# A change to a kernel

A Trainium2 kernel in raw Bass for eight cores. Each change is traced through the code before it is run; then its result is given, and at the end why.

## The inputs

From the reference program:

~~~python
kernel_name = 'mk_sandwich_d1_jaxref_1024_ff3187'
def setup_inputs(seed: int = 0):
    np.random.seed(seed)
    _w = jnp.asarray
    def _L0_attn_setup():
        import jax, jax.numpy as jnp
        import numpy as np
        B, S, H, HS, BLK = (4, 4096, 16, 1024, 64)
        D = HS // H
        key = jax.random.key(seed)
        ks = jax.random.split(key, 7)
        s = np.float32(1.0 / np.sqrt(HS))
        return {'hidden_states': jax.random.normal(ks[0], (B, S, HS), jnp.float32), 'Wq': jax.random.normal(ks[1], (HS, HS), jnp.float32) * s, 'bq': jax.random.normal(ks[2], (HS,), jnp.float32) * s, 'Wk': jax.random.normal(ks[3], (HS, HS), jnp.float32) * s, 'bk': jax.random.normal(ks[4], (HS,), jnp.float32) * s, 'Wv': jax.random.normal(ks[5], (HS, HS), jnp.float32) * s, 'bv': jax.random.normal(ks[6], (HS,), jnp.float32) * s}
    _L0_attn_in = _L0_attn_setup()
    def _L0_ffn_setup():
        import jax, jax.numpy as jnp
        import numpy as np
        DIM = 1024
        HIDDEN = 3072
        SCALE = 1.0 / 127.0
        def _dequant(w_int, dtype):
            return w_int.astype(dtype) * jnp.asarray(SCALE, dtype)
        key = jax.random.key(seed)
        k_x, k_g, k_u, k_d = jax.random.split(key, 4)
        x = jax.random.normal(k_x, (4, 2048, DIM), dtype=jnp.float32)
        w_gate = jax.random.randint(k_g, (HIDDEN, DIM), -127, 128, dtype=jnp.int32)
        w_up = jax.random.randint(k_u, (HIDDEN, DIM), -127, 128, dtype=jnp.int32)
        w_down = jax.random.randint(k_d, (DIM, HIDDEN), -127, 128, dtype=jnp.int32)
        return {'x': x, 'w_gate': w_gate, 'w_up': w_up, 'w_down': w_down}
    _L0_ffn_in = _L0_ffn_setup()
    _d = {
        "L0_attn_hidden_states": _L0_attn_in["hidden_states"],
        "L0_attn_Wq": _L0_attn_in["Wq"],
        "L0_attn_bq": _L0_attn_in["bq"],
        "L0_attn_Wk": _L0_attn_in["Wk"],
        "L0_attn_bk": _L0_attn_in["bk"],
        "L0_attn_Wv": _L0_attn_in["Wv"],
        "L0_attn_bv": _L0_attn_in["bv"],
        "L0_ffn_w_gate": _L0_ffn_in["w_gate"],
        "L0_ffn_w_up": _L0_ffn_in["w_up"],
        "L0_ffn_w_down": _L0_ffn_in["w_down"],
    }
    _x0 = _d["L0_attn_hidden_states"]
    _d["L0_attn_hidden_states"] = jax.random.normal(jax.random.fold_in(jax.random.key(seed), 1), (8, 4096, 1024), dtype=_x0.dtype)
    del _x0
    return _d
~~~

## The kernel

This version passes the check below. Parts that the changes do not touch are left out, as marked.

~~~python
import numpy as np
import concourse.bass as bass
import concourse.mybir as mybir
from concourse.bass_utils import run_bass_kernel_spmd
F32 = mybir.dt.float32
BF16 = mybir.dt.bfloat16
I32 = mybir.dt.int32
AF = mybir.ActivationFunctionType
ALU = mybir.AluOpType
S = 4096
DM = 1024
H = 16
FF = 3072
NT = S // 128
NCH = S // 512
NU = 8
NHC = FF // 128
NSLOT = NCH * NU
QSCALE = 0.125
DQ = float(np.float32(1.0 / 127.0))
S2 = DQ * DQ
EPS = 1e-5
VW = H * 65
PW = 4 * 1024
KW = 3 * 512 + 64
WHERE = {(0, 0): (2, 384), (0, 1): (2, 0), (1, 1): (2, 128), (1, 2): (3, 0),
         (2, 2): (3, 128), (2, 3): (3, 256), (3, 3): (3, 384), (3, 4): (2, 256)}
WQKV, MID, KV, PQ, TOP = 0, 49152, 98304, 147456, 172032
SLOTS = [(c, u) for c in range(NCH) for u in range(NU)]
KSEQ = [("h", 0, 0), ("h", 0, 1), ("h", 1, 0), ("h", 1, 1), ("h", 0, 2), ("h", 1, 2),
# ... lines 31 to 34 left out
K_OUT = {(a // 2 if kind == "h" else a, u): i + 1 for i, (kind, a, u) in enumerate(KSEQ)}
V_ORDER = [(0, 0), (1, 0), (2, 0), (0, 1), (1, 1), (2, 1), (3, 0), (3, 1)]
VSEQ = [(0, j, n) for n in range(2) for j in range(4)]
# ... lines 38 to 41 left out
V_OUT = {(4 * c + j, n): i + 1 for i, (c, j, n) in enumerate(VSEQ)}
UNITS = (1, 3, 0, 2)
TILES = [4 * c + j for c in (1, 2, 3, 4, 5, 6, 7, 0) for j in range(4)]
def masked_by(n):
    return 4 * (n + 1) + max(0, n + 1 - (NSLOT - NU))
def stored_by(buffer, count):
    return 16 * ((count - 1 - buffer) // 3 + 1)
class Queue:
    def __init__(self, e):
        self.e, self.seen = e, {}
    def wait_ge(self, sem, value):
        if self.seen.get(id(sem), 0) < value:
            self.e.wait_ge(sem, value)
            self.seen[id(sem)] = value
def build_nc():
    nc = bass.Bass("TRN2", target_bir_lowering=False)
    def dram_in(name, shape, dtype):
        return nc.dram_tensor(name, shape, dtype, kind="ExternalInput").ap()
# ... lines 60 to 69 left out
    out_d = nc.dram_tensor("out", [S, DM], F32, kind="ExternalOutput").ap()
    attn_d = nc.dram_tensor("attn_d", [S, DM], F32, kind="Internal").ap()
    x1_d = nc.dram_tensor("x1_d", [S, DM], F32, kind="Internal").ap()
    wgb_d = nc.dram_tensor("wgb_d", [NHC, 128, 1024], BF16, kind="Internal").ap()
    wub_d = nc.dram_tensor("wub_d", [NHC, 128, 1024], BF16, kind="Internal").ap()
    wdb_d = nc.dram_tensor("wdb_d", [NHC, 128, 1024], BF16, kind="Internal").ap()
    base = (nc.sbuf_base + 31) // 32 * 32
    def at(name, off, cols, dtype):
        return nc.alloc_sbuf_tensor_at(name, [128, cols], dtype, offset=base + off)
# ... lines 79 to 93 left out
    wst = at("wst", TOP, 4 * 1024, F32)
    gacc = at("gacc", TOP + 8192, VW, F32)
    ast = at("ast", TOP + 32768, 3 * 512, F32)
    wg_sb = at("wg_sb", WQKV, NHC * 1024, BF16)
    wu_sb = at("wu_sb", MID, NHC * 1024, BF16)
    wd_sb = at("wd_sb", KV, NHC * 1024, BF16)
    hsw = at("hsw", PQ, NHC * 512, BF16)
    x2T = at("x2T", TOP, 2 * 4096, BF16)
    xx = at("xx", TOP + 16384, 2 * DM, F32)
    attn = at("attn", TOP + 24576, DM, F32)
    xn2 = at("xn2", TOP + 28672, DM, BF16)
    sgb = at("sgb", TOP + 30720, 2 * 512, BF16)
    x1r = at("x1r", TOP + 34816, DM, F32)
    ident = at("ident_sb", TOP + 38912, 128, BF16)
    small = at("small", TOP + 39168, 184, F32)
    bqs, bk = small[:, 0:8], small[:, 8:16]
    mhalf = small[:, 16:17]
    st4 = small[:, 160:184]
    rzs = [small[:, 17 + i * 8:25 + i * 8] for i in range(3)]
    def st_(k):
        return small[:, 49 + k * 12:61 + k * 12]
    def mv_(k):
        return small[:, 109 + k * 2:111 + k * 2]
    def sc_(k, i):
        return small[:, 119 + k * 4 + i:120 + k * 4 + i]
    ps = nc.alloc_psum_tensor("ps", [128, 8 * 512], F32)
    rot, pc, psS = ps[:, 0:1024], ps[:, 1024:2048], ps[:, 2048:4096]
    gp, upp, yp = ps[:, 0:1024], ps[:, 1024:2048], ps[:, 2048:4096]
    def x_at(t):
        if t in (3, 4, 5):
            return (xx[:, 0:DM], xx[:, DM:2 * DM], attn[:])[t - 3]
        return xst[:, (t % 3) * DM:(t % 3 + 1) * DM]
    def xn_at(t):
        return xn[:, (t % 2) * DM:(t % 2 + 1) * DM]
    def xT_tile(t):
        return xTs[t // 4 % 3].rearrange("p (d k) -> p d k", d=8)[
            :, :, t % 4 * 128:(t % 4 + 1) * 128]
    def xT_bank(t):
        return psS[:, (t % 4) * 512:(t % 4 + 1) * 512].bitcast(BF16)
    def xT_sl(c, dc, lo, w):
        return xTs[c % 3][:, dc * 512 + lo:dc * 512 + lo + w]
    def rot_at(b):
        return rot[:, b * 512:(b + 1) * 512]
    def v_slot(t):
        return 10 if t == 0 else (t - 1) % 10
    def q_buf(c, u):
        o = (c * NU + u) % 2 * 512
        return qb[:, o:o + 512]
# ... lines 142 to 147 left out
    def v_tile(t, u, h):
        o = v_slot(t) * VW + (2 * u + h) * 65
        return v_sb[:, o:o + 65]
    def p_unit(c, u, i):
        o = (c * NU + u) % 2 * PW + i * 1024
        return pb[:, o:o + 1024].rearrange("p (h e) -> p h e", h=2)
    def s_bank(i):
        buf = 1 if i in (3, 2) else 0
        return psS[:, buf * 1024:(buf + 1) * 1024]
# ... lines 157 to 168 left out
    def span_of(c, i):
        return (128, 384) if i == 2 and c == 0 else (0, 512)
    w_stage = [wst[:, i * 1024:(i + 1) * 1024] for i in range(4)] + [xx[:, 0:DM], xx[:, DM:]]
    def wq_place(u):
        return u - 2 if u >= 6 else u % 4
    def xx_at(i):
        return xx[:, (i % 2) * DM:(i % 2 + 1) * DM]
    def x2T_at(n):
        return x2T[:, (n % 2) * 4096:(n % 2 + 1) * 4096]
    def ys_at(i):
        return yp[:, (i % 2) * 1024:(i % 2 + 1) * 1024]
    def half2(g):
        return slice((g % 2) * 512, (g % 2 + 1) * 512)
    def as_at(i, w):
        return ast[:, i % 3 * 512:i % 3 * 512 + w]
    def last_parts():
        ys = ys_at(NT - 1)
        return [(ys[:, 0:512], 0), (ys[:, 512:768], 512), (gp[:, 0:256], 768)]
    def sem(name):
        return nc.alloc_semaphore(name)
# ... lines 189 to 200 left out
    s_gate, s_silu, s_up, s_h = sem("s_gate"), sem("s_silu"), sem("s_up"), sem("s_h")
    s_y, s_var4, s_rstd4, s_ybias = sem("s_y"), sem("s_var4"), sem("s_rstd4"), sem("s_ybias")
    s_yn, s_yf, s_ylast = sem("s_yn"), sem("s_yf"), sem("s_ylast")
# ... lines 204 to 210 left out
    d_at, d_xx = sem("d_at"), [sem("d_xx%d" % i) for i in range(2)]
    d_x1 = [sem("d_x1%d" % i) for i in range(2)]
    d_x2T = [sem("d_x2T%d" % i) for i in range(4)]
    d_wg = [sem("d_wg%d" % i) for i in range(NHC // 2)]
    d_wd = [sem("d_wd%d" % i) for i in range(NHC // 2)]
    d_xr, d_out, d_end = sem("d_xr"), sem("d_out"), sem("d_end")
    def x_count(t):
        return 16 if t < 6 else 16 * (t // 3)
    def x_sem(t):
        return d_x[t if t < 6 else t % 3]
    def x1_count(i):
        return 16 * (i // 2 + 1)
    def wait_xT(q, t):
        if t < 8:
            q.wait_ge(s_xT, t + 1)
        else:
            q.wait_ge(d_xt[t % 4], 16 * (t // 4 - 1))
    def wk_staged(q, u):
        q.wait_ge(d_ws[u % 4], 16 * (u // 4 + 1))
    def wv_staged(q, i):
        q.wait_ge(d_ws[i % 4], 16 * (i // 4 + 3))
    def wq_staged(q, u):
        if u >= 6:
            q.wait_ge(d_ws[u - 2], 16)
        else:
            q.wait_ge(d_ws[u % 4], 16 * (u // 4 + 5))
    def tensor_program():
        te, q = nc.tensor, Queue(nc.tensor)
# ... lines 239 to 247 left out
        def transposes(t):
            q.wait_ge(s_xn, t + 1)
            q.wait_ge(s_ident, 1)
            if t >= 4:
                q.wait_ge(s_xT, t - 3)
            bank = xT_bank(t)
            for d in range(8):
                mm = te.transpose(bank[:, d * 128:(d + 1) * 128],
                                  xn_at(t)[:, d * 128:(d + 1) * 128], ident[:])
            mm.then_inc(s_tp, 1)
# ... lines 258 to 262 left out
        def k_half(p, u):
            c, h = p // 2, p % 2
            groups[1] += 1
            bank = rot_bank(s_k, groups[1])
            wk_wait(u)
            wait_xT(q, 2 * p)
            wait_xT(q, 2 * p + 1)
            for dc in range(8):
                mm = te.matmul(bank[:, 0:256], wk_sb[:, u * 1024 + dc * 128:u * 1024 + (dc + 1) * 128],
                               xT_sl(c, dc, h * 256, 256), start=(dc == 0), stop=(dc == 7))
            mm.then_inc(s_kmm, 1)
# ... lines 274 to 333 left out
        def pv(n):
            c, u = SLOTS[n]
            if n:
                q.wait_ge(s_ctx, n)
            q.wait_ge(s_p, 4 * n + 4)
            q.wait_ge(s_mask, masked_by(n))
            q.wait_ge(s_v, max(V_OUT[t, u // 4] for t in range(4 * c, 4 * c + 5)))
            j0 = 1 if c == 0 else 0
            for h in (0, 1):
# ... lines 343 to 350 left out
                for j in range(4):
                    mm = te.matmul(pc[:, h * 512 + 260:h * 512 + 325],
                                   p_unit(c, u, 0)[:, h, j * 128:(j + 1) * 128],
                                   v_tile(4 * c + 1 + j, u, h), start=(j == 0), stop=(j == 3))
            mm.then_inc(s_pv, 1)
        def gate(g):
            n, hc = g // NHC, g % NHC
            if g < 2:
                q.wait_ge(*free[g])
            else:
                q.wait_ge(s_silu, g - 1)
            for j in range(4):
                q.wait_ge(d_x2T[j], 16 * (n + 1))
            q.wait_ge(d_wg[hc // 2], 32)
            for dc in range(8):
                mm = te.matmul(gp[:, half2(g)], wg_sb[:, hc * 1024 + dc * 128:hc * 1024 + (dc + 1) * 128],
                               x2T_at(n)[:, dc * 512:(dc + 1) * 512], start=(dc == 0), stop=(dc == 7))
            mm.then_inc(s_gate, 1)
        def up(g):
            n, hc = g // NHC, g % NHC
            if g >= 2:
                q.wait_ge(s_h, g - 1)
            else:
                q.wait_ge(s_ctx, NSLOT)
            for dc in range(8):
                mm = te.matmul(upp[:, half2(g)], wu_sb[:, hc * 1024 + dc * 128:hc * 1024 + (dc + 1) * 128],
                               x2T_at(n)[:, dc * 512:(dc + 1) * 512], start=(dc == 0), stop=(dc == 7))
            mm.then_inc(s_up, 1)
        def down(i):
            n, tt = i // 4, i % 4
            if i >= 2:
                q.wait_ge(s_yf, i - 1)
            else:
                q.wait_ge(s_p, 4 * NSLOT)
            for hc in range(NHC):
                if tt == 0:
                    q.wait_ge(s_h, NHC * n + hc + 1)
                    q.wait_ge(d_wd[hc // 2], 16)
                for half in (0, 1):
                    mm = te.matmul(ys_at(i)[:, half * 512:(half + 1) * 512],
                                   hsw[:, hc * 512 + tt * 128:hc * 512 + (tt + 1) * 128],
                                   wd_sb[:, hc * DM + half * 512:hc * DM + (half + 1) * 512],
                                   start=(hc == 0), stop=(hc == NHC - 1))
            mm.then_inc(s_y, 1)
        def down_last():
            q.wait_ge(s_yf, NT - 2)
            for out, lo in last_parts():
                w = out.shape[1]
                for hc in range(NHC):
                    mm = te.matmul(out, hsw[:, hc * 512 + 384:(hc + 1) * 512],
                                   wd_sb[:, hc * DM + lo:hc * DM + lo + w],
                                   start=(hc == 0), stop=(hc == NHC - 1))
                mm.then_inc(s_ylast, 1)
        transposes(0)
        transposes(1)
        k_half(0, 0)
# ... lines 407 to 463 left out
        for n in range(NCH):
# ... lines 465 to 467 left out
                    gate(g)
                if g >= 2:
                    up(g)
            for i in range(4 * n, 4 * n + 4):
                if i == NT - 1:
                    down_last()
                else:
                    down(i)
    def vector_program():
        dv, q = nc.vector, Queue(nc.vector)
        bns = [0]
        lns = [0]
        def mean_var(k, lo, hi):
            bns[0] += 1
            dv.bn_stats(st_(k)[:, 0:6], lo)
            dv.bn_stats(st_(k)[:, 6:12], hi).then_inc(s_bn, 1)
            q.wait_ge(s_bn, bns[0])
            dv.bn_aggr(mv_(k), st_(k)).then_inc(s_mv, 1)
            q.wait_ge(s_mv, bns[0])
        def normalise(k, out, src):
            return dv.tensor_scalar(out, src, mv_(k)[:, 0:1], sc_(k, 1), ALU.subtract, ALU.mult)
# ... lines 489 to 567 left out
        def tile0_out():
            q.wait_ge(s_ctx, NSLOT)
            for i in range(2):
                to_attn(NSLOT + i, 1, 8, gacc[:, i * 520:(i + 1) * 520].rearrange(
                    "p (h t e) -> p h t e", t=1, e=65))
        def ln_b(i):
            q.wait_ge(d_at, 16 * (i + 1))
            mean_var(0, attn[:, 0:512], attn[:, 512:1024])
            dv.tensor_scalar(sc_(0, 0), mv_(0)[:, 1:2], EPS, None, ALU.add).then_inc(s_var2, 1)
# ... lines 577 to 583 left out
        def ln_d(i):
            q.wait_ge(s_x1, i + 1)
            mean_var(1, xx_at(i)[:, 0:512], xx_at(i)[:, 512:1024])
            dv.tensor_scalar(sc_(1, 0), mv_(1)[:, 1:2], EPS, None, ALU.add).then_inc(s_var3, 1)
        def ln_e(i):
            q.wait_ge(s_rstd3, i + 1)
# ... lines 590 to 593 left out
        def h_out(g):
            hc = g % NHC
            q.wait_ge(s_silu, g + 1)
            q.wait_ge(s_up, g + 1)
            dv.tensor_tensor(hsw[:, hc * 512:(hc + 1) * 512], upp[:, half2(g)],
                             sgb[:, half2(g)], ALU.mult).then_inc(s_h, 1)
        def y_out(i):
            ys = ys_at(i)
            q.wait_ge(s_y, i + 1)
            mean_var(2, ys[:, 0:512], ys[:, 512:1024])
            dv.tensor_scalar(sc_(2, 0), mv_(2)[:, 1:2], EPS / (S2 * S2), None,
                             ALU.add).then_inc(s_var4, 1)
            q.wait_ge(s_rstd4, i + 1)
            dv.scalar_tensor_tensor(sc_(2, 3), mv_(2)[:, 0:1], -1.0, sc_(2, 1),
                                    ALU.mult, ALU.mult).then_inc(s_ybias, 1)
            q.wait_ge(s_yn, i + 1)
            q.wait_ge(d_xr, 16 * (i + 1))
            dv.tensor_add(x1r[:], x1r[:], ys).then_inc(s_yf, 1)
        def y_last():
            i, xr, mv = NT - 1, xx[:, 0:DM], mv_(2)
            parts = last_parts()
            for p, (out, lo) in enumerate(parts):
                q.wait_ge(s_ylast, p + 1)
                for col in range(0, out.shape[1], 256):
                    k = (lo + col) // 256
                    dv.bn_stats(st4[:, k * 6:k * 6 + 6], out[:, col:col + 256]).then_inc(s_bn, 1)
            bns[0] += 4
            q.wait_ge(s_bn, bns[0])
            dv.bn_aggr(mv, st4).then_inc(s_mv, 1)
            q.wait_ge(s_mv, bns[0] - 3)
            dv.tensor_scalar(sc_(2, 0), mv[:, 1:2], EPS / (S2 * S2), None, ALU.add).then_inc(s_var4, 1)
            for out, _ in parts[0:2]:
                lns[0] += 1
                dv.tensor_scalar(out, out, mv[:, 0:1], None, ALU.subtract).then_inc(s_ln, 1)
            q.wait_ge(s_rstd4, i + 1)
            dv.scalar_tensor_tensor(sc_(2, 3), mv[:, 0:1], -1.0, sc_(2, 1),
                                    ALU.mult, ALU.mult).then_inc(s_ybias, 1)
            q.wait_ge(s_ln, lns[0])
            q.wait_ge(d_xx[0], 16 * (NT // 2 + 1))
            for out, lo in parts:
                cols = slice(lo, lo + out.shape[1])
                if lo < 768:
                    dv.scalar_tensor_tensor(xr[:, cols], out, sc_(2, 1), xr[:, cols],
                                            ALU.mult, ALU.add).then_inc(s_yf, 1)
                else:
                    q.wait_ge(s_yn, i + 1)
                    dv.tensor_add(xr[:, cols], xr[:, cols], out).then_inc(s_yf, 1)
        q_bank, v_bank, turn = {}, {}, [len(K_PRO)]
        for key in VSEQ[:8]:
# ... lines 643 to 705 left out
        for n in range(NCH):
            for hc in range(NHC):
                g = NHC * n + hc
                h_out(g)
                if g == 3:
                    tile0_out()
                i, step = 4 * (n + 1) + hc // 6, hc % 6
                if n + 1 < NCH and 1 <= step < 5:
                    ln_steps[step - 1](i)
            for i in range(4 * n, 4 * n + 4):
                if i == NT - 1:
                    y_last()
                else:
                    y_out(i)
    def scalar_program():
        ac, q = nc.scalar, Queue(nc.scalar)
        done = [0]
        def wk_cast(u):
            wk_staged(q, u)
            ac.activation(wk_sb[:, u * 1024:(u + 1) * 1024], w_stage[u % 4],
                          AF.Identity).then_inc(s_wka, 1)
        def wq_cast(u):
            wq_staged(q, u)
            ac.activation(wq_sb[:, u * 1024:(u + 1) * 1024], w_stage[wq_place(u)],
                          AF.Identity).then_inc(s_wq, 1)
        def xT_out(t):
            q.wait_ge(s_tp, t + 1)
            ac.activation(xT_tile(t), xT_bank(t).rearrange("p (d k) -> p d k", d=8),
                          AF.Identity).then_inc(s_xT, 1)
        def keys(out, bank, u):
            return ac.activation(out, bank, AF.Identity, bias=bk[:, u:u + 1], scale=1.0)
# ... lines 737 to 755 left out
        def exp(n, i):
            c, u = SLOTS[n]
            q.wait_ge(s_score, 4 * n + UNITS.index(i) + 1)
            lo, hi = span_of(c, i)
            ac.activation(p_unit(c, u, i)[:, :, lo:hi],
                          s_bank(i).rearrange("p (h e) -> p h e", h=2)[:, :, lo:hi],
                          AF.Exp).then_inc(s_p, 1)
        def silu(g):
            q.wait_ge(s_gate, g + 1)
            if g >= 2:
                q.wait_ge(s_h, g - 1)
            ac.activation(sgb[:, half2(g)], gp[:, half2(g)], AF.Silu, scale=DQ).then_inc(s_silu, 1)
        def y_norm(i):
            q.wait_ge(s_ybias, i + 1)
            out = last_parts()[2][0] if i == NT - 1 else ys_at(i)
            ac.activation(out, out, AF.Identity, bias=sc_(2, 3), scale=sc_(2, 1)).then_inc(s_yn, 1)
        k_bank, turn = {}, len(K_PRO)
        for i, (kind, a, u) in enumerate(K_PRO):
            if kind == "g":
                k_bank[a, u] = i % 2
        turn += 9
        for n, (c, u) in enumerate(SLOTS):
# ... lines 778 to 780 left out
            turn += (n + 1 < NSLOT) + (c + 1 < NCH) + (c == NCH - 2 and u >= 6)
        ac.dma_start(bqs, bq_d).then_inc(d_bias, 16)
        ac.dma_start(bk, bk_d).then_inc(d_bias, 16)
        q.wait_ge(s_mhalf, 1)
        ac.activation(sc_(0, 3), mhalf, AF.Exp)
# ... lines 786 to 825 left out
                wq_cast(n + 4)
        for n in range(NCH):
            for hc in range(NHC):
                silu(NHC * n + hc)
            for i in range(4 * n, 4 * n + 4):
                y_norm(i)
    def gpsimd_program():
        po, q = nc.gpsimd, Queue(nc.gpsimd)
        zeros = [0]
        own = [(s_ones, 1)]
        def power(k, var, rstd, i):
            q.wait_ge(var, i + 1)
            q.wait_ge(s_mhalf, 1)
            q.wait_ge(s_mask, zeros[0])
            own[0] = (rstd, i + 1)
            po.tensor_tensor(sc_(k, 1), sc_(k, 0), mhalf, ALU.pow).then_inc(rstd, 1)
        def mask(n, i):
            c, u = SLOTS[n]
            pg = p_unit(c, u, i)
            up, down = slice(64, 128), slice(0, 64)
            q.wait_ge(s_p, 4 * n + UNITS.index(i) + 1)
            q.wait_ge(*own[0])
            def both(rows, col):
                q.wait_ge(s_mask, zeros[0])
                zeros[0] += 1
                po.memset(pg[rows].rearrange("p h (g e) -> p h g e", g=2)[:, :, :, col:col + 64],
                          0.0).then_inc(s_mask, 1)
            def one(rows, col, w):
                q.wait_ge(s_mask, zeros[0])
                zeros[0] += 1
                po.memset(pg[rows, :, col:col + w], 0.0).then_inc(s_mask, 1)
            if i == 2 and c == 0:
                one(down, 128, 128)
# ... lines 859 to 866 left out
        def x1_store(i):
            t = TILES[i]
            q.wait_ge(s_x1, i + 1)
            po.dma_start(x1_d[t * 128:(t + 1) * 128, :], xx_at(i)).then_inc(d_x1[i % 2], 16)
        def ffn_load(i, w_sb, w_d, d):
            po.dma_start(w_sb[:, i * 2048:(i + 1) * 2048].rearrange("p (u e) -> p u e", u=2),
                         w_d[2 * i:2 * i + 2].rearrange("u p e -> p u e")).then_inc(d, 16)
        def gate_up_load(i):
            ffn_load(i, wg_sb, wgb_d, d_wg[i])
            ffn_load(i, wu_sb, wub_d, d_wg[i])
        def ln1_power(t):
            power(3 + t % 2, s_var1, s_rstd1, t)
        casts = [(w[i], wb[i]) for w, wb in ((wgT_d, wgb_d), (wuT_d, wub_d), (wdT_d, wdb_d))
                 for i in range(NHC)]
        po.memset(ident[:], 1.0).then_inc(s_id0, 1)
        q.wait_ge(s_id0, 1)
        po.affine_select(ident[:], ident[:], [[-1, 128]], ALU.is_equal, 0.0,
                         base=0, channel_multiplier=1).then_inc(s_ident, 1)
        po.memset(v_sb[:, 64:11 * VW:65], 1.0).then_inc(s_ones, 1)
        for t in range(8):
            ln1_power(t)
        for n, (c, u) in enumerate(SLOTS):
# ... lines 889 to 898 left out
            for w, wb in casts[max(n - 8, 0) * 3 // 2:max(n - 7, 0) * 3 // 2]:
                po.dma_start(wb, w).then_inc(d_cast, 16)
            if c == NCH - 1:
                q.wait_ge(d_cast, 16 * len(casts))
                q.wait_ge(s_k, len(KSEQ))
                q.wait_ge(s_vmm, len(VSEQ))
                q.wait_ge(s_qmm, 7 * NU)
                wait_xT(q, NT - 1)
                gate_up_load(u)
        q.wait_ge(s_score, 4 * NSLOT)
        q.wait_ge(s_up, 2)
        for n in range(NCH):
            for hc in range(NHC):
# ... lines 912 to 915 left out
                    x1_store(i)
                if n + 1 < NCH and step == 3:
                    power(1, s_var3, s_rstd3, i)
                if n == 0 and 2 <= hc < 6:
                    gate_up_load(hc + 6)
                elif n == 0 and 6 <= hc < 18:
                    ffn_load(hc - 6, wd_sb, wdb_d, d_wd[hc - 6])
            for i in range(4 * n, 4 * n + 4):
                power(2, s_var4, s_rstd4, i)
                if i < NT - 1:
                    t = TILES[i]
                    q.wait_ge(s_yf, i + 1)
                    po.dma_start(out_d[t * 128:(t + 1) * 128, :], x1r[:]).then_inc(d_out, 16)
    def sync_program():
        sy, q = nc.sync, Queue(nc.sync)
        def x_load(t):
            if t >= 9:
                q.wait_ge(s_xn, t - 2)
            elif t >= 6:
                q.wait_ge(s_xn, t - 5)
            sy.dma_start(x_at(t), x_in[t * 128:(t + 1) * 128, :]).then_inc(x_sem(t), 16)
        def wk_load(u):
            if u >= 4:
                q.wait_ge(s_wka, u - 3)
            sy.dma_start(w_stage[u % 4], wk_d[u]).then_inc(d_ws[u % 4], 16)
# ... lines 941 to 1003 left out
        def y_last():
            i, t = NT - 1, TILES[NT - 1]
            q.wait_ge(d_x1[1], x1_count(i))
            q.wait_ge(d_x1[0], x1_count(i - 1))
            q.wait_ge(s_xn2, NT)
            sy.dma_start(xx[:, 0:DM], x1_d[t * 128:(t + 1) * 128, :]).then_inc(d_xx[0], 16)
            for lo, hi, parts in ((0, 512, 1), (512, 1024, 3)):
                q.wait_ge(s_yf, NT - 1 + parts)
                sy.dma_start(out_d[t * 128:(t + 1) * 128, lo:hi], xx[:, lo:hi]).then_inc(d_end, 16)
# ... lines 1013 to 1062 left out
    K_PRO = KSEQ[:-6 * NU]
# ... lines 1064 to 1071 left out
    def rows(w, n):
        w = np.asarray(w).reshape(n, 128, -1, 128)
        return np.ascontiguousarray(w.transpose(0, 3, 2, 1)).reshape(n, 128, -1)
# ... lines 1075 to 1090 left out
~~~

## The check

Each version is built for the chip and then run in the instruction-level simulator with its race detector on. The run must end, and the outputs must be finite and agree with the reference within bounds. A version can fail by a data race, a semaphore race, a deadlock, NaN or inf, wrong values, a read of memory that it has not written, or a refusal by the build. The simulator fills memory that was never written with NaN and refuses most reads of bytes that still belong to an earlier tile.

## Change 1, to the kernel above

~~~diff
--- before.py
+++ after.py
@@ -42,6 +42,16 @@
 V_OUT = {(4 * c + j, n): i + 1 for i, (c, j, n) in enumerate(VSEQ)}
 UNITS = (1, 3, 0, 2)
 TILES = [4 * c + j for c in (1, 2, 3, 4, 5, 6, 7, 0) for j in range(4)]
+RING = 6
+STREAM = [("gate" if kind == 0 else "up", hc) for hc in range(NHC) for kind in (0, 1)
+          if kind == 0 or hc % 4 == 3]
+UP_KEPT = [hc for hc in range(NHC) if hc % 4 != 3]
+HK = NHC // 2
+PAIRS = NT // 2 - 1
+M3, M4, M1, M5, M2, M7, M6 = range(1, 8)
+HS1, HS5, HS2, HS7, HS6 = range(1, 6)
+W11, W12, W21, W22, WS1, WS6, WS7 = range(7)
+W_SLICES = 4
 def masked_by(n):
     return 4 * (n + 1) + max(0, n + 1 - (NSLOT - NU))
 def stored_by(buffer, count):
@@ -94,28 +104,34 @@
     wst = at("wst", TOP, 4 * 1024, F32)
     gacc = at("gacc", TOP + 8192, VW, F32)
     ast = at("ast", TOP + 32768, 3 * 512, F32)
-    wg_sb = at("wg_sb", WQKV, NHC * 1024, BF16)
-    wu_sb = at("wu_sb", MID, NHC * 1024, BF16)
-    wd_sb = at("wd_sb", KV, NHC * 1024, BF16)
+    ring = at("ring", WQKV, RING * 1024, BF16)
+    wu_sb = at("wu_sb", WQKV + RING * 2048, len(UP_KEPT) * 1024, BF16)
+    wd_sb = at("wd_sb", MID, 7 * HK * 512, BF16)
+    hx = at("hx", KV + 36864, 3 * HK * 128, BF16)
+    cT = at("cT", KV + 46080, 512, F32)
     hsw = at("hsw", PQ, NHC * 512, BF16)
     x2T = at("x2T", TOP, 2 * 4096, BF16)
     xx = at("xx", TOP + 16384, 2 * DM, F32)
     attn = at("attn", TOP + 24576, DM, F32)
     xn2 = at("xn2", TOP + 28672, DM, BF16)
     sgb = at("sgb", TOP + 30720, 2 * 512, BF16)
+    cs = at("cs", TOP + 32768, 512, F32)
     x1r = at("x1r", TOP + 34816, DM, F32)
     ident = at("ident_sb", TOP + 38912, 128, BF16)
-    small = at("small", TOP + 39168, 184, F32)
+    small = at("small", TOP + 39168, 202, F32)
     bqs, bk = small[:, 0:8], small[:, 8:16]
     mhalf = small[:, 16:17]
     st4 = small[:, 160:184]
     rzs = [small[:, 17 + i * 8:25 + i * 8] for i in range(3)]
     def st_(k):
-        return small[:, 49 + k * 12:61 + k * 12]
+        return small[:, 184:196] if k == 5 else small[:, 49 + k * 12:61 + k * 12]
     def mv_(k):
-        return small[:, 109 + k * 2:111 + k * 2]
+        return small[:, 196:198] if k == 5 else small[:, 109 + k * 2:111 + k * 2]
     def sc_(k, i):
-        return small[:, 119 + k * 4 + i:120 + k * 4 + i]
+        o = 198 + i if k == 5 else 119 + k * 4 + i
+        return small[:, o:o + 1]
+    def yk(i):
+        return 5 if i % 2 else 2
     ps = nc.alloc_psum_tensor("ps", [128, 8 * 512], F32)
     rot, pc, psS = ps[:, 0:1024], ps[:, 1024:2048], ps[:, 2048:4096]
     gp, upp, yp = ps[:, 0:1024], ps[:, 1024:2048], ps[:, 2048:4096]
@@ -176,7 +192,31 @@
     def x2T_at(n):
         return x2T[:, (n % 2) * 4096:(n % 2 + 1) * 4096]
     def ys_at(i):
-        return yp[:, (i % 2) * 1024:(i % 2 + 1) * 1024]
+        return ps[:, i % 4 * 1024:(i % 4 + 1) * 1024]
+    def c_bank(P, row, col):
+        o = P % 2 * 2048 + row * 1024 + col * 512
+        return ps[:, o:o + 512]
+    def h_at(hc, tile):
+        return hsw[:, hc * 512 + tile * 128:hc * 512 + (tile + 1) * 128]
+    def h_rows(lo, hi, tile):
+        return hsw[:, lo * 512:hi * 512].rearrange("p (k t) -> p k t", k=hi - lo)[
+            :, :, tile * 128:(tile + 1) * 128]
+    def hx_at(s, k):
+        return hx[:, (s * HK + k) * 128:(s * HK + k + 1) * 128]
+    def hx_rows(s, lo, hi):
+        return hx[:, (s * HK + lo) * 128:(s * HK + hi) * 128].rearrange(
+            "p (k t) -> p k t", k=hi - lo)
+    def w_at(b, k, lo=0, hi=512):
+        return wd_sb[:, (b * HK + k) * 512 + lo:(b * HK + k) * 512 + hi]
+    def w_rows(b, lo, hi):
+        return wd_sb[:, (b * HK + lo) * 512:(b * HK + hi) * 512]
+    def ring_at(k):
+        return ring[:, k % RING * 1024:(k % RING + 1) * 1024]
+    def stream_index(kind, g):
+        return g // NHC * len(STREAM) + STREAM.index((kind, g % NHC))
+    def hs_count(P, s, part=1):
+        n, p = P // 2, P % 2
+        return 15 * n + s + (10 if p else 5 * part)
     def half2(g):
         return slice((g % 2) * 512, (g % 2 + 1) * 512)
     def as_at(i, w):
@@ -211,8 +251,13 @@
     d_at, d_xx = sem("d_at"), [sem("d_xx%d" % i) for i in range(2)]
     d_x1 = [sem("d_x1%d" % i) for i in range(2)]
     d_x2T = [sem("d_x2T%d" % i) for i in range(4)]
-    d_wg = [sem("d_wg%d" % i) for i in range(NHC // 2)]
-    d_wd = [sem("d_wd%d" % i) for i in range(NHC // 2)]
+    d_fill = [sem("d_fill%d" % i) for i in range(RING)]
+    d_ring = [sem("d_ring%d" % i) for i in range(RING)]
+    d_wu = [sem("d_wu%d" % i) for i in range(len(UP_KEPT) // 2)]
+    d_wd = [sem("d_wd%d" % i) for i in range(4)]
+    s_ws, s_hs, s_m = sem("s_ws"), sem("s_hs"), sem("s_m")
+    s_s3, s_s34, s_t, s_u = sem("s_s3"), sem("s_s34"), sem("s_t"), sem("s_u")
+    s_w, s_c11, s_c22 = sem("s_w"), sem("s_c11"), sem("s_c22")
     d_xr, d_out, d_end = sem("d_xr"), sem("d_out"), sem("d_end")
     def x_count(t):
         return 16 if t < 6 else 16 * (t // 3)
@@ -353,17 +398,26 @@
                                    p_unit(c, u, 0)[:, h, j * 128:(j + 1) * 128],
                                    v_tile(4 * c + 1 + j, u, h), start=(j == 0), stop=(j == 3))
             mm.then_inc(s_pv, 1)
+        def streamed(kind, g):
+            k = stream_index(kind, g)
+            if k < RING:
+                q.wait_ge(d_fill[k], 16)
+            else:
+                q.wait_ge(d_ring[k % RING], 16 * (k // RING))
+            return ring_at(k)
         def gate(g):
             n, hc = g // NHC, g % NHC
             if g < 2:
                 q.wait_ge(*free[g])
             else:
                 q.wait_ge(s_silu, g - 1)
+            if n and hc < 2:
+                q.wait_ge(s_yf, 4 * n - 2)
             for j in range(4):
                 q.wait_ge(d_x2T[j], 16 * (n + 1))
-            q.wait_ge(d_wg[hc // 2], 32)
+            w = streamed("gate", g)
             for dc in range(8):
-                mm = te.matmul(gp[:, half2(g)], wg_sb[:, hc * 1024 + dc * 128:hc * 1024 + (dc + 1) * 128],
+                mm = te.matmul(gp[:, half2(g)], w[:, dc * 128:(dc + 1) * 128],
                                x2T_at(n)[:, dc * 512:(dc + 1) * 512], start=(dc == 0), stop=(dc == 7))
             mm.then_inc(s_gate, 1)
         def up(g):
@@ -372,35 +426,91 @@
                 q.wait_ge(s_h, g - 1)
             else:
                 q.wait_ge(s_ctx, NSLOT)
+            if hc % 4 == 3:
+                w = streamed("up", g)
+            else:
+                r = UP_KEPT.index(hc)
+                q.wait_ge(d_wu[r // 2], 16)
+                w = wu_sb[:, r * 1024:(r + 1) * 1024]
             for dc in range(8):
-                mm = te.matmul(upp[:, half2(g)], wu_sb[:, hc * 1024 + dc * 128:hc * 1024 + (dc + 1) * 128],
+                mm = te.matmul(upp[:, half2(g)], w[:, dc * 128:(dc + 1) * 128],
                                x2T_at(n)[:, dc * 512:(dc + 1) * 512], start=(dc == 0), stop=(dc == 7))
             mm.then_inc(s_up, 1)
-        def down(i):
-            n, tt = i // 4, i % 4
-            if i >= 2:
-                q.wait_ge(s_yf, i - 1)
-            else:
+        def down_pair(P):
+            n, p = P // 2, P % 2
+            ta, tb = 2 * p, 2 * p + 1
+            c11, c12 = c_bank(P, 0, 0), c_bank(P, 0, 1)
+            c21, c22 = c_bank(P, 1, 0), c_bank(P, 1, 1)
+            if p == 0:
+                q.wait_ge(s_silu, NHC * (n + 1))
+            elif n == 0:
                 q.wait_ge(s_p, 4 * NSLOT)
-            for hc in range(NHC):
-                if tt == 0:
-                    q.wait_ge(s_h, NHC * n + hc + 1)
-                    q.wait_ge(d_wd[hc // 2], 16)
-                for half in (0, 1):
-                    mm = te.matmul(ys_at(i)[:, half * 512:(half + 1) * 512],
-                                   hsw[:, hc * 512 + tt * 128:hc * 512 + (tt + 1) * 128],
-                                   wd_sb[:, hc * DM + half * 512:hc * DM + (half + 1) * 512],
-                                   start=(hc == 0), stop=(hc == NHC - 1))
-            mm.then_inc(s_y, 1)
-        def down_last():
-            q.wait_ge(s_yf, NT - 2)
+            else:
+                q.wait_ge(s_yf, 4 * n)
+            if P == 0:
+                q.wait_ge(s_ws, 5 * W_SLICES)
+            for k in range(HK):
+                mm = te.matmul(c12, h_at(k, ta), w_at(W12, k), start=(k == 0), stop=(k == HK - 1),
+                               skip_group_check=True)
+            mm.then_inc(s_m, 1)
+            for k in range(HK):
+                q.wait_ge(s_h, NHC * n + HK + k + 1)
+                mm = te.matmul(c21, h_at(HK + k, tb), w_at(W21, k), start=(k == 0), stop=(k == HK - 1),
+                               skip_group_check=True)
+            mm.then_inc(s_m, 1)
+            q.wait_ge(s_hs, hs_count(P, HS1))
+            for k in range(HK):
+                mm = te.matmul(c11, hx_at(0, k), w_at(WS1, k), start=(k == 0), stop=(k == HK - 1),
+                               skip_group_check=True)
+            mm.then_inc(s_m, 1)
+            q.wait_ge(s_hs, hs_count(P, HS5))
+            q.wait_ge(s_s3, P + 1)
+            for k in range(HK):
+                mm = te.matmul(c12, hx_at(1, k), w_at(W22, k), start=False, stop=(k == HK - 1),
+                               skip_group_check=True)
+            mm.then_inc(s_m, 1)
+            q.wait_ge(s_hs, hs_count(P, HS2))
+            q.wait_ge(s_s34, P + 1)
+            for k in range(HK):
+                mm = te.matmul(c21, hx_at(2, k), w_at(W11, k), start=False, stop=(k == HK - 1),
+                               skip_group_check=True)
+            mm.then_inc(s_m, 1)
+            q.wait_ge(s_hs, hs_count(P, HS7))
+            q.wait_ge(s_t, P + 1)
+            for k in range(HK):
+                mm = te.matmul(c11, h_at(HK + k, ta), w_at(WS7, k), start=False, stop=(k == HK - 1),
+                               skip_group_check=True)
+            mm.then_inc(s_m, 1)
+            q.wait_ge(s_hs, hs_count(P, HS6))
+            for k in range(HK):
+                mm = te.matmul(c22, h_at(k, tb), w_at(WS6, k), start=(k == 0), stop=(k == HK - 1),
+                               skip_group_check=True)
+            mm.then_inc(s_m, 1)
+        def down_part(out, tile, s, lo, hi):
+            if lo < 512:
+                for k in range(HK):
+                    te.matmul(out, h_at(HK + k, tile), w_at(W21, k, lo, hi), start=(k == 0), stop=False)
+                for k in range(HK):
+                    mm = te.matmul(out, hx_at(s, k), w_at(W11, k, lo, hi),
+                                   start=False, stop=(k == HK - 1))
+            else:
+                for k in range(HK):
+                    te.matmul(out, h_at(k, tile), w_at(W12, k, lo - 512, hi - 512),
+                              start=(k == 0), stop=False)
+                for k in range(HK):
+                    mm = te.matmul(out, hx_at(s, k), w_at(W22, k, lo - 512, hi - 512),
+                                   start=False, stop=(k == HK - 1))
+            return mm
+        def down_last_pair():
+            ys = ys_at(NT - 2)
+            q.wait_ge(s_yf, NT - 4)
+            q.wait_ge(s_hs, hs_count(PAIRS, HS5))
+            down_part(ys[:, 0:512], 2, 1, 0, 512)
+            down_part(ys[:, 512:1024], 2, 1, 512, 1024).then_inc(s_y, 1)
             for out, lo in last_parts():
-                w = out.shape[1]
-                for hc in range(NHC):
-                    mm = te.matmul(out, hsw[:, hc * 512 + 384:(hc + 1) * 512],
-                                   wd_sb[:, hc * DM + lo:hc * DM + lo + w],
-                                   start=(hc == 0), stop=(hc == NHC - 1))
-                mm.then_inc(s_ylast, 1)
+                if lo == 768:
+                    q.wait_ge(s_yf, NT - 2)
+                down_part(out, 3, 0, lo, lo + out.shape[1]).then_inc(s_ylast, 1)
         transposes(0)
         transposes(1)
         k_half(0, 0)
@@ -468,11 +578,11 @@
                     gate(g)
                 if g >= 2:
                     up(g)
-            for i in range(4 * n, 4 * n + 4):
-                if i == NT - 1:
-                    down_last()
-                else:
-                    down(i)
+            down_pair(2 * n)
+            if n + 1 < NCH:
+                down_pair(2 * n + 1)
+            else:
+                down_last_pair()
     def vector_program():
         dv, q = nc.vector, Queue(nc.vector)
         bns = [0]
@@ -597,20 +707,84 @@
             q.wait_ge(s_up, g + 1)
             dv.tensor_tensor(hsw[:, hc * 512:(hc + 1) * 512], upp[:, half2(g)],
                              sgb[:, half2(g)], ALU.mult).then_inc(s_h, 1)
-        def y_out(i):
-            ys = ys_at(i)
-            q.wait_ge(s_y, i + 1)
-            mean_var(2, ys[:, 0:512], ys[:, 512:1024])
-            dv.tensor_scalar(sc_(2, 0), mv_(2)[:, 1:2], EPS / (S2 * S2), None,
+        def w_sum(x):
+            b, lo = x // W_SLICES, x % W_SLICES * (HK // W_SLICES)
+            out, one, two, op = ((WS6, W11, W12, ALU.add), (WS1, W11, W22, ALU.add),
+                                 (W12, W12, W22, ALU.subtract), (WS7, W21, W22, ALU.add),
+                                 (W21, W21, W11, ALU.subtract))[b]
+            q.wait_ge(d_wd[one], 32)
+            q.wait_ge(d_wd[two], 32)
+            hi = lo + HK // W_SLICES
+            dv.tensor_tensor(w_rows(out, lo, hi), w_rows(one, lo, hi), w_rows(two, lo, hi),
+                             op).then_inc(s_ws, 1)
+        def h_sum(P, s, lo, hi):
+            ta, tb = P % 2 * 2, P % 2 * 2 + 1
+            h11, h21 = h_rows(lo, hi, ta), h_rows(lo, hi, tb)
+            h12, h22 = h_rows(HK + lo, HK + hi, ta), h_rows(HK + lo, HK + hi, tb)
+            q.wait_ge(s_h, NHC * (P // 2) + HK + hi)
+            if s == HS1:
+                q.wait_ge(s_m, 7 * (P - 1) + M1)
+                op = dv.tensor_tensor(hx_rows(0, lo, hi), h11, h22, ALU.add)
+            elif s == HS5:
+                q.wait_ge(s_m, 7 * (P - 1) + M5)
+                op = dv.tensor_tensor(hx_rows(1, lo, hi), h11, h12, ALU.add)
+            elif s == HS2:
+                q.wait_ge(s_m, 7 * (P - 1) + M2)
+                op = dv.tensor_tensor(hx_rows(2, lo, hi), h21, h22, ALU.add)
+            elif s == HS7:
+                op = dv.tensor_tensor(h12, h12, h22, ALU.subtract)
+            else:
+                op = dv.tensor_tensor(h21, h21, h11, ALU.subtract)
+            op.then_inc(s_hs, 1)
+        def h_sum_last(s):
+            q.wait_ge(s_m, 7 * (PAIRS - 1) + (M1 if s == 0 else M5))
+            dv.tensor_tensor(hx_rows(s, 0, HK), h_rows(0, HK, 3 - s), h_rows(HK, NHC, 3 - s),
+                             ALU.add).then_inc(s_hs, 1)
+        def c_s34(P):
+            q.wait_ge(s_s3, P + 1)
+            q.wait_ge(s_m, 7 * P + M4)
+            dv.tensor_tensor(cs[:], c_bank(P, 1, 0), cs[:], ALU.add).then_inc(s_s34, 1)
+        def c_t(P):
+            q.wait_ge(s_s34, P + 1)
+            q.wait_ge(s_m, 7 * P + M1)
+            dv.tensor_tensor(cT[:], c_bank(P, 0, 0), cs[:], ALU.add).then_inc(s_t, 1)
+        def c_u(P):
+            q.wait_ge(s_m, 7 * P + M5)
+            dv.tensor_tensor(cs[:], cs[:], c_bank(P, 0, 1), ALU.subtract).then_inc(s_u, 1)
+        def c_w(P):
+            q.wait_ge(s_t, P + 1)
+            q.wait_ge(s_m, 7 * P + M2)
+            dv.tensor_tensor(cT[:], cT[:], c_bank(P, 1, 0), ALU.subtract).then_inc(s_w, 1)
+        def c_11(P):
+            q.wait_ge(s_u, P + 1)
+            q.wait_ge(s_m, 7 * P + M7)
+            dv.tensor_tensor(c_bank(P, 0, 0), c_bank(P, 0, 0), cs[:], ALU.add).then_inc(s_c11, 1)
+        def c_22(P):
+            q.wait_ge(s_w, P + 1)
+            q.wait_ge(s_m, 7 * P + M6)
+            dv.tensor_tensor(c_bank(P, 1, 1), c_bank(P, 1, 1), cT[:], ALU.add).then_inc(s_c22, 1)
+        def y_stats(i):
+            ys, k = ys_at(i), yk(i)
+            if i == NT - 2:
+                q.wait_ge(s_y, 1)
+            elif i % 2:
+                q.wait_ge(s_c22, i // 2 + 1)
+            else:
+                q.wait_ge(s_c11, i // 2 + 1)
+            mean_var(k, ys[:, 0:512], ys[:, 512:1024])
+            dv.tensor_scalar(sc_(k, 0), mv_(k)[:, 1:2], EPS / (S2 * S2), None,
                              ALU.add).then_inc(s_var4, 1)
+        def y_bias(i):
+            k = yk(i)
             q.wait_ge(s_rstd4, i + 1)
-            dv.scalar_tensor_tensor(sc_(2, 3), mv_(2)[:, 0:1], -1.0, sc_(2, 1),
+            dv.scalar_tensor_tensor(sc_(k, 3), mv_(k)[:, 0:1], -1.0, sc_(k, 1),
                                     ALU.mult, ALU.mult).then_inc(s_ybias, 1)
+        def y_add(i):
             q.wait_ge(s_yn, i + 1)
             q.wait_ge(d_xr, 16 * (i + 1))
-            dv.tensor_add(x1r[:], x1r[:], ys).then_inc(s_yf, 1)
+            dv.tensor_add(x1r[:], x1r[:], ys_at(i)).then_inc(s_yf, 1)
         def y_last():
-            i, xr, mv = NT - 1, xx[:, 0:DM], mv_(2)
+            i, xr, mv = NT - 1, xx[:, 0:DM], mv_(yk(NT - 1))
             parts = last_parts()
             for p, (out, lo) in enumerate(parts):
                 q.wait_ge(s_ylast, p + 1)
@@ -621,19 +795,19 @@
             q.wait_ge(s_bn, bns[0])
             dv.bn_aggr(mv, st4).then_inc(s_mv, 1)
             q.wait_ge(s_mv, bns[0] - 3)
-            dv.tensor_scalar(sc_(2, 0), mv[:, 1:2], EPS / (S2 * S2), None, ALU.add).then_inc(s_var4, 1)
+            dv.tensor_scalar(sc_(yk(NT - 1), 0), mv[:, 1:2], EPS / (S2 * S2), None, ALU.add).then_inc(s_var4, 1)
             for out, _ in parts[0:2]:
                 lns[0] += 1
                 dv.tensor_scalar(out, out, mv[:, 0:1], None, ALU.subtract).then_inc(s_ln, 1)
             q.wait_ge(s_rstd4, i + 1)
-            dv.scalar_tensor_tensor(sc_(2, 3), mv[:, 0:1], -1.0, sc_(2, 1),
+            dv.scalar_tensor_tensor(sc_(yk(NT - 1), 3), mv[:, 0:1], -1.0, sc_(yk(NT - 1), 1),
                                     ALU.mult, ALU.mult).then_inc(s_ybias, 1)
             q.wait_ge(s_ln, lns[0])
             q.wait_ge(d_xx[0], 16 * (NT // 2 + 1))
             for out, lo in parts:
                 cols = slice(lo, lo + out.shape[1])
                 if lo < 768:
-                    dv.scalar_tensor_tensor(xr[:, cols], out, sc_(2, 1), xr[:, cols],
+                    dv.scalar_tensor_tensor(xr[:, cols], out, sc_(yk(NT - 1), 1), xr[:, cols],
                                             ALU.mult, ALU.add).then_inc(s_yf, 1)
                 else:
                     q.wait_ge(s_yn, i + 1)
@@ -706,20 +880,67 @@
         for n in range(NCH):
             for hc in range(NHC):
                 g = NHC * n + hc
+                if n and hc == 0:
+                    y_add(4 * n - 2)
+                    y_bias(4 * n - 1)
                 h_out(g)
                 if g == 3:
                     tile0_out()
                 i, step = 4 * (n + 1) + hc // 6, hc % 6
                 if n + 1 < NCH and 1 <= step < 5:
                     ln_steps[step - 1](i)
-            for i in range(4 * n, 4 * n + 4):
-                if i == NT - 1:
-                    y_last()
-                else:
-                    y_out(i)
+                if n and hc == 2:
+                    y_add(4 * n - 1)
+                if n == 0 and 3 <= hc < 3 + 5 * W_SLICES:
+                    w_sum(hc - 3)
+                if hc >= NHC - 6 and hc < NHC - 1:
+                    h_sum(2 * n, hc - (NHC - 6) + HS1, 0, HK // 2)
+            P, i = 2 * n, 4 * n
+            for s in (HS1, HS5, HS2, HS7, HS6):
+                h_sum(P, s, HK // 2, HK)
+            c_s34(P)
+            c_t(P)
+            if n + 1 < NCH:
+                h_sum(P + 1, HS1, 0, HK)
+                c_u(P)
+                h_sum(P + 1, HS5, 0, HK)
+                c_w(P)
+                h_sum(P + 1, HS2, 0, HK)
+                h_sum(P + 1, HS7, 0, HK)
+                h_sum(P + 1, HS6, 0, HK)
+            else:
+                h_sum_last(0)
+                c_u(P)
+                h_sum_last(1)
+                c_w(P)
+            c_11(P)
+            y_stats(i)
+            c_22(P)
+            y_bias(i)
+            y_stats(i + 1)
+            y_add(i)
+            y_bias(i + 1)
+            if n + 1 < NCH:
+                c_s34(P + 1)
+                c_t(P + 1)
+                c_u(P + 1)
+                y_add(i + 1)
+                c_w(P + 1)
+                c_11(P + 1)
+                y_stats(i + 2)
+                c_22(P + 1)
+                y_bias(i + 2)
+                y_stats(i + 3)
+            else:
+                y_add(i + 1)
+                y_stats(i + 2)
+                y_bias(i + 2)
+                y_add(i + 2)
+                y_last()
     def scalar_program():
         ac, q = nc.scalar, Queue(nc.scalar)
         done = [0]
+        loads = [RING]
         def wk_cast(u):
             wk_staged(q, u)
             ac.activation(wk_sb[:, u * 1024:(u + 1) * 1024], w_stage[u % 4],
@@ -765,10 +986,21 @@
             if g >= 2:
                 q.wait_ge(s_h, g - 1)
             ac.activation(sgb[:, half2(g)], gp[:, half2(g)], AF.Silu, scale=DQ).then_inc(s_silu, 1)
+            while loads[0] < min(stream_index("gate", g) + RING + 1, NCH * len(STREAM)):
+                k = loads[0]
+                kind, hc = STREAM[k % len(STREAM)]
+                ac.dma_start(ring_at(k), (wgb_d if kind == "gate" else wub_d)[hc]
+                             ).then_inc(d_ring[k % RING], 16)
+                loads[0] += 1
+        def s3(P):
+            q.wait_ge(s_m, 7 * P + M3)
+            if P:
+                q.wait_ge(s_c11, P)
+            ac.activation(cs[:], c_bank(P, 0, 1), AF.Identity).then_inc(s_s3, 1)
         def y_norm(i):
             q.wait_ge(s_ybias, i + 1)
-            out = last_parts()[2][0] if i == NT - 1 else ys_at(i)
-            ac.activation(out, out, AF.Identity, bias=sc_(2, 3), scale=sc_(2, 1)).then_inc(s_yn, 1)
+            out, k = last_parts()[2][0] if i == NT - 1 else ys_at(i), yk(i)
+            ac.activation(out, out, AF.Identity, bias=sc_(k, 3), scale=sc_(k, 1)).then_inc(s_yn, 1)
         k_bank, turn = {}, len(K_PRO)
         for i, (kind, a, u) in enumerate(K_PRO):
             if kind == "g":
@@ -826,9 +1058,16 @@
                 wq_cast(n + 4)
         for n in range(NCH):
             for hc in range(NHC):
+                if n and hc < 2:
+                    y_norm(4 * n - 2 + hc)
                 silu(NHC * n + hc)
-            for i in range(4 * n, 4 * n + 4):
-                y_norm(i)
+            s3(2 * n)
+            y_norm(4 * n)
+            if n + 1 < NCH:
+                s3(2 * n + 1)
+            y_norm(4 * n + 1)
+        y_norm(NT - 2)
+        y_norm(NT - 1)
     def gpsimd_program():
         po, q = nc.gpsimd, Queue(nc.gpsimd)
         zeros = [0]
@@ -868,12 +1107,23 @@
             t = TILES[i]
             q.wait_ge(s_x1, i + 1)
             po.dma_start(x1_d[t * 128:(t + 1) * 128, :], xx_at(i)).then_inc(d_x1[i % 2], 16)
-        def ffn_load(i, w_sb, w_d, d):
-            po.dma_start(w_sb[:, i * 2048:(i + 1) * 2048].rearrange("p (u e) -> p u e", u=2),
-                         w_d[2 * i:2 * i + 2].rearrange("u p e -> p u e")).then_inc(d, 16)
-        def gate_up_load(i):
-            ffn_load(i, wg_sb, wgb_d, d_wg[i])
-            ffn_load(i, wu_sb, wub_d, d_wg[i])
+        def ring_load(k):
+            kind, hc = STREAM[k]
+            po.dma_start(ring_at(k), (wgb_d if kind == "gate" else wub_d)[hc]).then_inc(d_fill[k], 16)
+        def up_load(r):
+            one, two = UP_KEPT[2 * r:2 * r + 2]
+            po.dma_start(wu_sb[:, r * 2048:(r + 1) * 2048].rearrange("p (u e) -> p u e", u=2),
+                         wub_d[one:two + 1:two - one].rearrange("u p e -> p u e")
+                         ).then_inc(d_wu[r], 16)
+        def down_load(b, half):
+            row, col, lo = b // 2, b % 2, half * (HK // 2)
+            po.dma_start(w_rows(b, lo, lo + HK // 2).rearrange("p (u e) -> p u e", e=512),
+                         wdb_d[row * HK + lo:row * HK + lo + HK // 2][:, :, col * 512:(col + 1) * 512]
+                         .rearrange("u p e -> p u e")).then_inc(d_wd[b], 16)
+        def out_store(i):
+            t = TILES[i]
+            q.wait_ge(s_yf, i + 1)
+            po.dma_start(out_d[t * 128:(t + 1) * 128, :], x1r[:]).then_inc(d_out, 16)
         def ln1_power(t):
             power(3 + t % 2, s_var1, s_rstd1, t)
         casts = [(w[i], wb[i]) for w, wb in ((wgT_d, wgb_d), (wuT_d, wub_d), (wdT_d, wdb_d))
@@ -904,7 +1154,12 @@
                 q.wait_ge(s_vmm, len(VSEQ))
                 q.wait_ge(s_qmm, 7 * NU)
                 wait_xT(q, NT - 1)
-                gate_up_load(u)
+                if u < RING:
+                    ring_load(u)
+                if u < 5:
+                    up_load(u)
+                if u >= 4:
+                    down_load(u // 2 - 2, u % 2)
         q.wait_ge(s_score, 4 * NSLOT)
         q.wait_ge(s_up, 2)
         for n in range(NCH):
@@ -916,16 +1171,23 @@
                     x1_store(i)
                 if n + 1 < NCH and step == 3:
                     power(1, s_var3, s_rstd3, i)
+                if n and hc == 2:
+                    out_store(4 * n - 1)
                 if n == 0 and 2 <= hc < 6:
-                    gate_up_load(hc + 6)
-                elif n == 0 and 6 <= hc < 18:
-                    ffn_load(hc - 6, wd_sb, wdb_d, d_wd[hc - 6])
-            for i in range(4 * n, 4 * n + 4):
-                power(2, s_var4, s_rstd4, i)
-                if i < NT - 1:
-                    t = TILES[i]
-                    q.wait_ge(s_yf, i + 1)
-                    po.dma_start(out_d[t * 128:(t + 1) * 128, :], x1r[:]).then_inc(d_out, 16)
+                    up_load(hc + 3)
+                    down_load(hc // 2 + 1, hc % 2)
+            i = 4 * n
+            power(yk(i), s_var4, s_rstd4, i)
+            power(yk(i + 1), s_var4, s_rstd4, i + 1)
+            out_store(i)
+            out_store(i + 1)
+            power(yk(i + 2), s_var4, s_rstd4, i + 2)
+            if n + 1 < NCH:
+                power(yk(i + 3), s_var4, s_rstd4, i + 3)
+                out_store(i + 2)
+            else:
+                out_store(i + 2)
+                power(yk(i + 3), s_var4, s_rstd4, i + 3)
     def sync_program():
         sy, q = nc.sync, Queue(nc.sync)
         def x_load(t):
~~~

### Trace

1. The diff in order.
- Constants: `STREAM` (24 gates + 6 ups = 30), `UP_KEPT` (18), `HK`=12, `PAIRS`=15, M-counts 1..7.
- SBUF: `ring`, smaller `wu_sb`, `wd_sb` of seven blocks at MID, `hx`, `cT`, `cs` over `ast`, `small` 184→202.
- PSUM: `ys_at` now rotates over all eight banks; `c_bank` gives an even pair banks 0-3 and an odd pair banks 4-7.
- Semaphores: `d_fill`, `d_ring`, `d_wu`, `d_wd[4]`, `s_ws`, `s_hs`, `s_m`, `s_s3`..`s_c22`.
- Tensor: streamed weights; `down` becomes the seven-product `down_pair`; `down_last_pair`.
- Vector: `w_sum`, `h_sum`, the `c_*` combinations, split y steps.
- Scalar: ring loads in `silu`, `s3`, moved `y_norm`.
- GpSimd: new loads, reordered powers and stores.

2. Space. `ring` is 12288 B and `wu_sb` 36864 B, ending at 49152 = MID. `wd_sb` is 86016 B, ending at 135168 = KV+36864. `hx` takes 9216 B to KV+46080, and `cT` 2048 B to KV+48128, below PQ. `cs` ends at TOP+34816, where `x1r` begins. `small` grows by 72 B, to 172032+39168+808 = 212008 above `base`. The Trainium skill's SBUF page gives about 208 KiB (212992 B). `base` is not printed, but growth is only 72 B. Indices 184:196, 196:198 and 198:202 are disjoint from `st4`.

3. Is the algebra right? The w sums give WS6=W11+W12, WS1=W11+W22, W12−W22, WS7=W21+W22, W21−W11, in an order where each block is read before being changed. Weights reach 127, so sums up to 254 are exact in bf16. `cs` becomes M3, M3+M4, then M4−M5; `cT` becomes M1+M3+M4, then M1+M3−M2. `c_11` leaves M1+M7+M4−M5, and `c_22` leaves M6+M1+M3−M2. All four blocks are right. Only the h sums round in bf16. `down_part` uses A12(W21−W11)+(A11+A12)W11, also right. Each `c_*` operation has one PSUM input and writes fp32, which is legal.

4. Counts. Per n, `s_hs` gains 5 early halves, 5 late halves and 5 for the odd pair; `hs_count` gives 15n+s+5 and 15n+s+10. At the end, `hs_count(15, HS5)` = 105+2+10 = 117, reached by `h_sum_last(1)`. `s_m` increments in the order M3, M4, M1, M5, M2, M7, M6, matching 1..7. Closed.

5. Ring. Load k=6 is issued in `silu(0)`, after `s_gate` reaches 1, into slot 0; its reader waits `d_ring[0]` ≥ 16·1. A later load k is issued only when k−6 ≤ `stream_index("gate", g)`. A streamed up of lower index precedes that gate on the tensor queue, and the tensor page says matmuls complete in program order. One load is in flight per slot semaphore. Closed.

6. Loads. `up_load` covers r=0..4, then 5..8. `down_load` covers blocks 0,1 and then 2,3, two halves each, against waits of 32. Early bytes lie in WQKV 0..32768 and MID 0..24576, inside what the earlier version filled there after the same waits. WS blocks in KV are written after `h_out(3)`, which waits `s_up` ≥ 4. Slice `2:5:2` gives 2 and 4. `cs` lies over `ast` slot 0, whose last store is in lines left out (to_attn, ctx_store, sync_program); that order stays open.

7. Does `x1r` make a cycle? The end of n waits for `s_yf` 4n+3, given by `y_add(4n+2)` at the start of vector trip n+1. That needs `y_norm(4n+2)`, which scalar issues before its first silu of trip n+1. No printed cycle. Powers alternate k=2 and 5; `y_stats(i+2)` follows `y_add(i)`, which waited for `s_yn`.

8. Accumulation onto used banks. M5 onto c12 waits `s_s3`, M2 onto c21 waits `s_s34`, M7 onto c11 waits `s_t`; `start=False` then adds where bits are set, as the PSUM page states. Closed.

9. Gate and up banks after a pair. The next trip's gates write banks 0,1 and its ups banks 2,3. `q.wait_ge(s_yf, 4 * n - 2)` covers tiles 4n−4 and 4n−3, the even pair's readers. The odd pair waits `s_yf` ≥ 4n before banks 4-7. The last part in bank 0 waits `s_yf` 30. Closed.

10. Now the reverse: does an even pair wait for the readers of gate and up? c11 and c12 are banks 0,1; `q.wait_ge(s_silu, NHC * (n + 1))` covers both. c22 is bank 3; M6 waits HS6, whose late half waits `s_h` 24n+24. That leaves c21, bank 2: `c_bank(P,1,0)` starts at column 1024, exactly `upp` half 0.

11. The last reader of bank 2 in trip n is `h_out(24n+22)`, reading `upp[:, half2(g)]` with g even; its completion makes `s_h` 24n+23. M4's first matmul has k=0 and waits only `s_h` ≥ 24n+13. Take n=1: the reader is g=46 and completes at `s_h`=47; k=0 waits for 37.

12. Does something earlier imply 47? `up(47)` waits `s_h` ≥ 46, so only `h_out(45)` is done. `s_silu` ≥ 48 includes `silu(47)`, which also waits `s_h` ≥ 46. M3 before M4 has no `s_h` or `s_hs` wait. `Queue` has already seen 46, so waits for 37..46 (k=0..9) emit nothing; the first new one is 47 at k=10. Ten matmuls to bank 2 may therefore run before that vector read finishes.

13. For n=0, `q.wait_ge(s_ws, 20)` helps: `w_sum(19)` is issued at hc=22 after `h_out(22)` on the vector queue, a strict FIFO. That wait is under `if P == 0` only. From n=1 to 7 nothing replaces it; the early `h_sum` at hc=22 is not waited for by M3 or M4.

14. By time, gate 47, up 47 and M3 give the vector engine several microseconds, so the bytes are likely read first and values likely right. That is timing, not order. The PSUM page states that TensorE writing and VectorE reading one bank and quadrant together is a collision and asks for a semaphore guard by bank.

15. Weighing. Algebra, counts, ring and space close. The unguarded write of c21 in bank 2 against `h_out(24n+22)` exists for every n ≥ 1, whatever the unseen lines about other buffers hold. The `ast`/`cs` overlap is a weaker, unresolved second. The forecast is a data race on PSUM bank 2, met at pair P=2; if the detector counts only actual overlap in time, the version could pass.

Verdict before the run: it fails with a data race (chance of passing: 27 in 100).

### Result

The version failed with a data race.

~~~text
PsumBankConflict: PSUM bank conflict (core 0): PE WRITE(ps) and the earlier DVE READ(ps) both use PSUM bank 2, partitions 0-31, and nothing orders them: the earlier instruction is DVE instruction #778 and engine PE is only synchronized with DVE instructions through #772.
Prior Instruction I-12582 : DVE TensorTensor out=[dt.bfloat16@hsw_68_set+11264:[[12288, 128], [1, 512]]] in=[dt.float32@ps_set+1024:[[4096, 128], [1, 512]], dt.bfloat16@sgb_73_set:[[1024, 128], [1, 512]]] op=AluOpType.mult  update:S[s_h]++1
Current Instruction I-6828 :  PE Matmult out=[dt.float32@ps_set+1024:[[4096, 128], [1, 512]]] in=[dt.bfloat16@wd_sb_65_set+12288:[[43008, 128], [1, 512]], dt.bfloat16@hsw_68_set+6272:[[12288, 128], [1, 128]]] start_tensor_calc=True stop_tensor_calc=False tile_size=(128, 128) tile_position=(0, 0) 
~~~

## Trying a fix

Steps 10 to 12 found it: DVE #778 is h_out(46), hsw offset 11264 = 22·512; PE's 6272 = 12·512+128 is M4's k=0, P=2. M4 needs s_h ≥ 24n+23 before first writing c21; waiting there leaves M3 free. Other printed banks are guarded.

~~~diff
--- before.py
+++ after.py
@@ -455,5 +455,5 @@
             mm.then_inc(s_m, 1)
             for k in range(HK):
-                q.wait_ge(s_h, NHC * n + HK + k + 1)
+                q.wait_ge(s_h, NHC * n + max(HK + k + 1, NHC - 1))
                 mm = te.matmul(c21, h_at(HK + k, tb), w_at(W21, k), start=(k == 0), stop=(k == HK - 1),
                                skip_group_check=True)
~~~

M4 at k=0 now waits for s_h of 24n+23, so h_out(24n+22) has finished reading bank 2. Its own inputs come from gates and ups queued before the pair, so no cycle arises; k=11 still waits for 24n+24. No count or space changes. The run passed pair 0 before stopping, which supports the cs overlap and ring. The odd pairs, the last pair and bf16 rounding remain untested and could hide a second fault. Chance of passing: 77 in 100.

The patched version passed the check.

The passing run confirms that the raised wait cures the fault, for every later trip too. It gives up running up to ten M4 matmuls before `h_out(24n+22)` ends. `h_out(46)` and `P=2` are inferred, since the message prints no trip. "The odd pairs" were not all untested: `down_pair(1)` is issued before `down_pair(2)`. The patched version was not run on a chip.

## Why change 1 failed

Before the change, `down` wrote `yp`, banks 4-7, apart from `upp`, so no down product met a reader of the gate or up banks; only the last part used bank 0. The deciding rule is in the Trainium skill's PSUM page: TensorE writes and VectorE reads of one bank and quadrant need ordering. A chip would raise `PSUM_COLLISION` where the two overlap in time; no run here shows how often they do.

The trace in hindsight. The forecast was right, and for the real cause. Steps 10 to 13 decided it and hold: bank 2, `h_out(24n+22)`, the seen value 46 for n=1, and the `P == 0` wait that protects only the first pair.

Step 14's "several microseconds" was a timing guess, and no run settles it. Step 6 left the `ast`/`cs` overlap open because its last store is in left-out lines; the patched version has the same overlap unchanged, and the simulator accepted it. The gap from #772 to #778 is likely `ln_d` (four instructions) and one `h_sum`, though `ln_steps` is not printed.

To carry over. When matmul outputs move into PSUM banks that another phase still reads, list each bank's last access by another engine and compare its exact semaphore count with what all the waits before the first new write imply, including later trips where a first-trip-only wait is gone.
